# A change to a kernel

A Trainium2 kernel in raw Bass. Each change is traced through the code before it is run; then its result is given, and at the end why.

## The inputs

From the reference program:

~~~python
kernel_name = 'mk_xattn_seq_d2_seqx_r4_a7b5fe'
~~~

The reference program's inputs, by name, type and shape:

~~~text
x: float32 [16, 128, 512]
ctx_2048: float32 [16, 128, 512]
mask_1x1xSxS2_fc1: float32 [1, 1, 128, 128]
mask_Bx1xSxS2_ff1: float32 [16, 1, 128, 128]
mask_BxS2_bf1: bool [16, 128]
L0_xattn_ln1_s: float32 [512]
L0_xattn_ln1_b: float32 [512]
L0_xattn_w_qkv: float32 [512, 1536]
L0_xattn_b_qkv: float32 [1536]
L0_xattn_w_ao: float32 [512, 512]
L0_xattn_b_ao: float32 [512]
L0_xattn_ln2_s: float32 [512]
L0_xattn_ln2_b: float32 [512]
L0_xattn_w_q: float32 [512, 512]
L0_xattn_b_q: float32 [512]
L0_xattn_w_kv: float32 [512, 1024]
L0_xattn_b_kv: float32 [1024]
L0_xattn_w_co: float32 [512, 512]
L0_xattn_b_co: float32 [512]
L0_xattn_ln3_s: float32 [512]
L0_xattn_ln3_b: float32 [512]
L0_xattn_w1: float32 [512, 2048]
L0_xattn_b1: float32 [2048]
L0_xattn_w2: float32 [2048, 512]
L0_xattn_b2: float32 [512]
L1_xattn_Wq: float32 [512, 512]
L1_xattn_Wk: float32 [512, 512]
L1_xattn_Wv: float32 [512, 512]
L1_xattn_Wo: float32 [512, 512]
L1_xattn_ln_gamma: float32 [512]
L1_xattn_ln_beta: float32 [512]
L1_xattn_gate: float32 [1]
~~~

## The kernel

This version passes the check below. Parts that the changes do not touch are left out, as marked.

~~~python
from collections import namedtuple
from contextlib import ExitStack
import concourse.bass as bass
from concourse import mybir
NB, T, H = 16, 128, 512
NH, HD = 16, 32
KC = H // 128
GB = 2
GT = GB * T
NG = NB // GB
FF = 4 * H
NPAIR = FF // 256
# ... lines 13 to 17 left out
A, B, D = 0, 1, 2
# ... lines 19 to 31 left out
Step = namedtuple("Step", "phase b prev ends units fill weight ahead")
# ... lines 33 to 38 left out
def attention_steps(phase):
    steps = []
    for b in range(NB):
        odd, q = b % 2, b // 2
        fill, units = None, [None] * 3
# ... lines 44 to 59 left out
        if b < 12 or (phase == A and b < 14):
            units = [(phase, q + 1, 3 * odd + i) for i in range(3)]
        elif phase == A:
            units = [(B, 0, 3 * odd + i) for i in range(3)]
        elif b < 14:
            units = [(phase, 7, (0, 4)[odd]), (phase, 7, (1, 5)[odd]), None]
        elif phase == B:
            units = [None, (phase, 7, (2, 3)[odd]), None]
        else:
            units = [(phase, 7, (2, 3)[odd]), None, None]
        weight = None if phase == D or (phase == B and b >= 14) else (b // 4 + (4, 8)[phase], b % 4)
        steps.append(Step(phase, b, b > 0 or phase == B, b > 1 or phase == B, units, fill, weight, None))
    return steps
STEPS = [attention_steps(p) for p in (A, B, D)]
for _p in (A, B, D):
    _next = STEPS[_p][1:] + (STEPS[B][:1] if _p == A else [])
    STEPS[_p] = [s._replace(ahead=n.fill) for s, n in zip(STEPS[_p], _next)] + STEPS[_p][len(_next):]
FILLS = ([ln_fill(0, 0, 0), ln_fill(0, 1, 1)] + [s.fill for p in (A, B) for s in STEPS[p] if s.fill]
         + [mlp_fill(q) for q in range(1, NG)] + [ln_fill(3, 0, 1), raw_fill(D, 0, 0), ln_fill(3, 1, 1)]
         + [s.fill for s in STEPS[D] if s.fill])
BEFORE = dict(zip(FILLS[1:], FILLS))
STEP_FILLS = ({s.fill for p in (A, B, D) for s in STEPS[p] if s.fill} | {ln_fill(3, 1, 1)}) - {FILLS[2]}
CHUNKS = [(u, c) for u in (2, 0, 1, 3) for c in range(KC)]
CHUNKS += [_s.weight for _s in STEPS[A] + STEPS[B] if _s.weight]
# ... lines 84 to 101 left out
for _s in STEPS[A] + STEPS[B]:
# ... lines 103 to 113 left out
for _p in (A, B, D):
    if _p == D:
        _ORDER += [(D, 0, n) for n in range(6)]
    _ORDER += [u for s in STEPS[_p] for u in s.units if u]
HALF_COUNT = {u: n + 1 for n, u in enumerate(_ORDER)}
PLACE = {u: n for p in (A, B, D) for s in STEPS[p] for n, u in enumerate(s.units) if u}
# ... lines 120 to 130 left out
def build(nc, x, enc, mask_a, mask_b, mask_d, weights, columns, rows, gate, ident_in, out):
# ... lines 132 to 134 left out
    with ExitStack() as ctx:
# ... lines 136 to 168 left out
        ps = ctx.enter_context(nc.psum_tensor("psum", [128, 8, 512], f32))
        S_BANK, F_BANK, T_BANK, U_BANK = 0, 2, 4, 6
        spread = nc.dram_tensor("row_sums_spread", (4, KC * T), f32, kind="Internal").ap()
        xs = [x] + [nc.dram_tensor(f"stream{n}", (NB * T, H), f32, kind="Internal").ap() for n in (1, 2, 3)] + [out]
# ... lines 173 to 200 left out
        s_rc = sem("row_sums_out")
# ... lines 202 to 209 left out
        s_th = sem("tanh")
        s_wlod = sem("w_lo_by_dve")
        s_stat = sem("ln_statistics")
        s_xhat = sem("normalised")
        s_fhi = sem("fill_hi")
        s_rlo = sem("raw_fill_lo")
        s_mba = sem("mask_bias_of_a")
        s_mb = sem("mask_bias_made")
        s_mb2 = sem("mask_bias_inf")
        s_masked = sem("masked")
        s_max = sem("row_max")
        s_rt = sem("row_sum_inverse")
        s_rq = sem("last_row_sum_inverse")
        s_scaled = sem("last_rows_scaled")
        s_cx = sem("ctx_normalised")
        s_ptd = sem("probT_by_dve")
        s_clo = sem("ctx_lo")
        s_v = sem("v_out")
        s_x = sem("stream_updated")
        s_in = sem("tanh_argument")
        s_gy = sem("gelu_twice")
        s_ghi = sem("gelu_hi")
        s_glo = sem("gelu_lo")
        s_power = sem("minus_half_set")
        s_rstd0 = sem("ln_rstd_of_first_tile")
        s_wlo = sem("w_lo")
        s_rstd = sem("ln_rstd")
        s_flo = sem("fill_lo")
        s_biased = sem("biased")
        s_resb = sem("residual_plus_bias")
        heads = lambda v: v.rearrange("p (h n) -> p h n", n=T)
        hidden_x, hidden_w = (v[:, :, :, :].rearrange("p g c n -> p (g c n)") for v in (qT, kT))
        hx = lambda n: hidden_x[:, 512 * (n % 4):512 * (n % 4) + 512]
        hw = lambda n: hidden_w[:, 512 * (n % 4):512 * (n % 4) + 512]
        slot_of = lambda unit: unit % SLOTS
# ... lines 245 to 251 stand in the diff
            return F_BANK if fill in STEP_FILLS else T_BANK
        def source(fill):
            if fill.ln is None:
                return enc if fill.phase == B else xs[3]
            return (x, xs[1], xs[2], enc)[fill.ln]
        def bias_row(name):
            return rows[ROW[name]:ROW[name] + 1, :].to_broadcast([128, H])
        def sp_program():
            def load_tiles(fill):
                was = BEFORE.get(fill)
                for t in range(GB):
                    if was:
                        if was.ln is None:
                            sp.wait_ge(s_fr, 2 * was.n + t + 1)
                        else:
                            sp.wait_ge(s_flo, 2 * was.n + t + 1)
                    dst = lnx[:, t, :]
                    src = source(fill)[bass.ds(fill.q * GT + t * T, T), :]
                    sp.dma_start(dst, src).then_inc((s_rawx if fill.ln is None else s_lnx)[t], 16)
            def load_chunk(chunk):
                buf, n = STAGE_OF[chunk]
                if n > 1:
                    was = STAGED[buf][n - 2]
                    if was in LO_COUNT_DVE:
                        sp.wait_ge(s_wlod, LO_COUNT_DVE[was])
                    else:
                        sp.wait_ge(s_wlo, LO_COUNT[was])
                sp.dma_start(raw[:, buf, :], weights[chunk[0], chunk[1], :, :]).then_inc(s_raw[buf], 16)
            def load_residual(slot, n, stream, row):
                if n > 0:
                    sp.wait_ge(s_store[slot], 16 * n)
                sp.dma_start(res[:, slot, :], xs[stream][bass.ds(row * T, T), :]).then_inc(s_res[slot], 16)
            def store_residual(slot, count, stream, row):
                sp.wait_ge(s_x, count)
                sp.dma_start(xs[stream][bass.ds(row * T, T), :], res[:, slot, :]).then_inc(s_store[slot], 16)
# ... lines 287 to 310 left out
            def step(st):
                g = item(st)
                if st.ends and g not in (2, 34):
                    store_stream(g - 3)
                if st.ends:
# ... lines 316 to 322 left out
                if st.prev:
# ... lines 324 to 347 left out
            for st in STEPS[A]:
# ... lines 349 to 353 left out
            for st in STEPS[B]:
# ... lines 355 to 394 left out
            load_tiles(STEPS[D][0].fill)
            for st in STEPS[D]:
# ... lines 397 to 404 left out
        def pe_program():
            def half_out(phase, q, n):
                name, half = HALVES[phase][n]
                if name != "v":
                    pe.wait_ge(s_qk, qk_count(phase, q, n))
                elif phase == D:
                    pe.wait_ge(s_va, 2 * q + half + 1)
                else:
                    pe.wait_ge(s_v, 16 * phase + 2 * q + half + 1)
            def project(phase, q, n, bank, parts=(0, 1)):
                name, half = HALVES[phase][n]
                unit = UNITS[phase][name]
                slot = slot_of(unit)
                buf = q % 2 if phase == A else int((name == "q") == (phase == B))
                if 0 in parts:
                    last = half if name == "v" else 1
                    if phase == A:
                        pe.wait_ge(s_flo, 2 * ln_fill(0, q, 0).n + last + 1)
                    elif phase == B and name != "q":
                        pe.wait_ge(s_rlo, 2 * raw_fill(B, q, 0).n + last + 1)
                    elif phase == B:
                        pe.wait_ge(s_flo, 2 * ln_fill(1, q, 0).n + last + 1)
                    elif name != "q":
                        pe.wait_ge(s_flo, 2 * ln_fill(3, q, 0).n + last + 1)
                    else:
                        pe.wait_ge(s_rlo, 2 * raw_fill(D, q, 0).n + last + 1)
                    if q == 0:
                        if (unit, KC - 1) in LO_COUNT_DVE:
                            pe.wait_ge(s_wlod, LO_COUNT_DVE[unit, KC - 1])
                        else:
                            pe.wait_ge(s_wlo, LO_COUNT[unit, KC - 1])
                        if unit == 1:
                            pe.wait_ge(s_wlod, LO_COUNT_DVE[1, 1])
                for part in parts:
                    if name == "v":
                        tok = slice(T * half, T * half + T)
                        for c in range(2 * part, 2 * part + 2):
                            for i, (a, w) in enumerate(((xhi, whi), (xhi, wlo), (xlo, whi))):
                                mm = pe.matmul(ps[:, bank, :], a[:, buf, c, tok], w[:, slot, c, :],
                                               start=c == 0 and i == 0, stop=c == KC - 1 and i == 2)
                    else:
                        o = slice(128 * (2 * half + part), 128 * (2 * half + part) + 128)
                        for c in range(KC):
                            for i, (w, a) in enumerate(((whi, xhi), (whi, xlo), (wlo, xhi))):
                                mm = pe.matmul(ps[:, bank, GT * part:GT * part + GT], w[:, slot, c, o], a[:, buf, c, :],
                                               start=c == 0 and i == 0, stop=c == KC - 1 and i == 2)
                if 1 in parts:
                    mm.then_inc(s_half, 1)
            def scores(g, before):
# ... lines 454 to 456 left out
                    pe.wait_ge(s_masked, 2 * g)
                if before:
                    fill_out(before)
                if g == 32:
                    pe.wait_ge(s_x, 48)
                tk = slice(T * half, T * half + T)
                for c in range(KC):
                    for j in range(4):
                        r = slice(32 * j, 32 * j + 32)
                        mm = pe.matmul(ps[:, S_BANK + j, T * c:T * c + T], qT[r, gp, c, tk], kT[r, gp, c, tk],
                                       start=True, stop=True)
                mm.then_inc(s_scores, 1)
            def fill_out(fill):
                if fill.ln is None:
                    pe.wait_ge(s_rlo, 2 * fill.n + 2)
                else:
                    pe.wait_ge(s_y, fill.n + 1)
            def transpose_prob(g, c, before):
                bank = T_BANK + c % 2
                if g == 47:
                    pe.wait_ge(s_scaled, c + 1)
                else:
                    pe.wait_ge(s_exp, 4 * g + c + 1)
                if c >= 2:
                    if c % 2 == 0:
                        pe.wait_ge(s_pta, 2 * g + 1)
                    else:
                        pe.wait_ge(s_ptd, 2 * g + 1)
                elif before:
                    fill_out(before)
                else:
                    pe.wait_ge(s_cx, 2 * (g - 1) + c + 1)
                for j in range(4):
                    s = T * (4 * c + j)
                    mm = pe.transpose(ps[:, bank, T * j:T * j + T], prob[:, g % 2, s:s + T], ident[:, :])
# ... lines 492 to 499 stand in the diff
                    pe.wait_ge(s_x, g - 1 if g < 32 else g + 15)
                pe.transpose(ps[0:NH, row_sum_bank(g), 0:T], rtotal[:, g % 2, :], ident[:, :]).then_inc(s_r, 1)
            def row_sums_out(g):
                pe.wait_ge(s_rc, g + 1)
            def times_v(g):
                phase, q, gp, half = g // 16, (g % 16) // 2, (g // 2) % 2, g % 2
                pe.wait_ge(s_pta, 2 * g + 2)
                pe.wait_ge(s_ptd, 2 * g + 2)
                if phase == D:
                    pe.wait_ge(s_va, 2 * q + half + 1)
                else:
                    pe.wait_ge(s_v, 16 * phase + 2 * q + half + 1)
                for c in range(KC):
                    for j in range(4):
                        h = 4 * c + j
                        mm = pe.matmul(ps[32 * j:32 * j + 32, T_BANK + c // 2, T * c:T * c + T], vv[:, gp, half, h * HD:h * HD + HD],
                                       prob[:, g % 2, T * h:T * h + T], start=True, stop=True)
                    mm.then_inc(s_pv, 1)
            def fill_transpose(fill, before):
                if fill == ln_fill(3, 1, 1):
                    pe.wait_ge(s_x, 32 + 2 * (NG - 1))
                elif fill in STEP_FILLS:
                    pe.wait_ge(s_masked, 2 * before + 2)
                elif isinstance(before, Fill):
                    fill_out(before)
                elif before is not None:
                    pe.wait_ge(s_cx, 2 * before + 2)
                for t in range(GB):
                    if fill.ln is None:
                        pe.wait_ge(s_rawx[t], 16 * (fill.n + 1))
                    else:
                        pe.wait_ge(s_xhat, 2 * fill.n + t + 1)
                    for c in range(KC):
                        mm = pe.transpose(ps[:, fill_bank(fill) + t, 128 * c:128 * c + 128], lnx[:, t, 128 * c:128 * c + 128], ident[:, :])
                    mm.then_inc(s_fr if fill.ln is None else s_ft, 1)
            def project_out(g):
                slot = slot_of(UNITS[g // 16]["o"])
# ... lines 537 to 547 left out
            def w1(p, halves=(0, 1)):
                g, jp = divmod(p, NPAIR)
                unit, bank, gp = W1_UNIT[jp // 2], U_BANK + hidden_bank(p), (g + 1) % 2
# ... lines 551 to 564 left out
                    mm.then_inc(s_h, 1)
            def w2(p):
                g, j = divmod(p, NPAIR)
                unit, gb = W2_UNIT[j // 2], gelu_buffer(p)
                slot = slot_of(unit)
                pe.wait_ge(s_glo, p + 1)
                if g == 0 and j % 2 == 0:
                    pe.wait_ge(s_wlo, LO_COUNT[unit, KC - 1])
                for t in range(GB):
                    acc = 2 * (1 - g % 2) + t
                    if j == 0:
                        if g == 0:
                            pe.wait_ge(s_masked, 64)
                        elif g > 1:
                            pe.wait_ge(s_x, 32 + 2 * (g - 2) + t + 1)
                    n = 0
                    for e in range(2):
                        tok = slice(GT * e + T * t, GT * e + T * t + T)
                        for a, w in ((chi, whi), (chi, wlo), (clo, whi)):
                            mm = pe.matmul(ps[:, acc, :], a[:, gb, tok], w[:, slot, 2 * (j % 2) + e, :],
                                           start=j == 0 and n == 0, stop=j == NPAIR - 1 and n == 5)
                            n += 1
                mm.then_inc(s_w2, 1)
            def w1_bank_free(p):
                if p == 0:
                    half_out(B, 7, 4)
                elif p < 5:
                    pe.wait_ge(s_hx, p)
                elif p == 5:
                    pe.wait_ge(s_x, 32)
                else:
                    pe.wait_ge(s_hx, p - 1)
            def step(i, st):
                phase, b = st.phase, st.b
# ... lines 599 to 604 stand in the diff
                    scores(g, ln_fill(3, 1, 1))
                else:
                    scores(g, was.fill if was and was.fill in STEP_FILLS else None)
# ... lines 608 to 614 stand in the diff
                if st.prev:
                    row_sums(g - 1)
                    transpose_prob(g - 1, 0, {1: FILLS[2], 33: raw_fill(D, 0, 0)}.get(g))
# ... lines 618 to 625 stand in the diff
                    transpose_prob(g - 1, 2, None)
# ... lines 627 to 633 stand in the diff
                    half_out(*st.units[1])
                    project_out(g - 2)
            def last_steps_of_b():
                for b in (14, 15):
# ... lines 638 to 643 stand in the diff
                    transpose_prob(g - 1, 0, None)
                    transpose_prob(g - 1, 1, None)
                    row_sums_out(g - 1)
                    project(*unit, U_BANK + 1)
                    transpose_prob(g - 1, 2, None)
                    transpose_prob(g - 1, 3, None)
                    w1_bank_free(2 * b - 27)
                    w1(2 * b - 27)
                    half_out(*unit)
                    project_out(g - 2)
                times_v(30)
                w2(0)
                row_sums(31)
                transpose_prob(31, 0, None)
                transpose_prob(31, 1, None)
                row_sums_out(31)
                project_out(30)
                transpose_prob(31, 2, None)
                transpose_prob(31, 3, None)
                w1_bank_free(4)
                w1(4)
                times_v(31)
                w2(1)
                project_out(31)
# ... lines 668 to 678 stand in the diff
                row_sums_out(45)
                project_out(44)
                times_v(45)
                scores(47, None)
                half_out(D, 7, 2)
                project(D, 7, 3, U_BANK)
                row_sums(46)
                transpose_prob(46, 0, None)
                transpose_prob(46, 1, None)
                row_sums_out(46)
                project_out(45)
                transpose_prob(46, 2, None)
                transpose_prob(46, 3, None)
                times_v(46)
                transpose_prob(47, 0, None)
                transpose_prob(47, 1, None)
                half_out(D, 7, 3)
                project_out(46)
                transpose_prob(47, 2, None)
                transpose_prob(47, 3, None)
                times_v(47)
                project_out(47)
            def warm_up(times):
                for k in range(times):
                    pe.transpose(ps[:, U_BANK + 1, 128 * (k % 4):128 * (k % 4) + 128], ident[:, :], ident[:, :])
            def first_values():
                def product(t, a, w, c, first, last):
                    return pe.matmul(ps[:, U_BANK + t, :], a[:, 0, c, T * t:T * t + T], w[:, 2, c, :], start=first, stop=last)
                for t in range(GB):
                    pe.wait_ge(s_fhi, t + 1)
                    for c in range(KC):
                        if t == 0:
                            pe.wait_ge(s_whi, HI_COUNT[2, c])
                        product(t, xhi, whi, c, c == 0, False)
# ... lines 713 to 730 left out
            half_out(A, 0, 4)
            project(A, 0, 0, U_BANK)
            half_out(A, 0, 5)
            project(A, 0, 1, U_BANK + 1)
            fill_transpose(FILLS[1], FILLS[0])
            half_out(A, 0, 0)
            project(A, 0, 2, U_BANK)
            half_out(A, 0, 1)
            project(A, 0, 3, U_BANK + 1)
            for phase in (A, B):
                for i, st in enumerate(STEPS[phase]):
                    if phase == A and i == 0:
                        half_out(A, 0, 2)
                        half_out(A, 0, 3)
# ... lines 745 to 764 left out
            project(D, 0, 0, U_BANK)
            w2(NG * NPAIR - 1)
            pe.wait_ge(s_hx, NG * NPAIR)
            project(D, 0, 1, U_BANK + 1)
            fill_transpose(ln_fill(3, 1, 1), None)
            for n in range(2, 6):
                half_out(D, 0, n - 2)
                project(D, 0, n, U_BANK + n % 2)
            half_out(D, 0, 4)
            half_out(D, 0, 5)
            for i, st in enumerate(STEPS[D]):
# ... lines 776 to 778 left out
        def act_program():
# ... lines 780 to 800 left out
            def qk_out(phase, q, n):
                name, half = HALVES[phase][n]
                gp, bank = q % 2, U_BANK + unit_bank(phase, q, n)
# ... lines 804 to 818 left out
            def v_out(q, n):
                half = HALVES[D][n][1]
                bank = U_BANK + unit_bank(D, q, n)
                turn = 16 + q
                act.wait_ge(s_half, half_count(D, q, n))
                act.wait_ge(s_pv, 4 * (2 * (turn - 2) + half + 1))
                act.activation(vv[:, q % 2, half, :], ps[:, bank, :], ACT.Copy).then_inc(s_va, 1)
            def half_out(phase, q, n):
                if HALVES[phase][n][0] != "v":
                    qk_out(phase, q, n)
                elif phase == D:
                    v_out(q, n)
# ... lines 831 to 844 left out
            def row_sums_out(g):
                act.wait_ge(s_r, g + 1)
                if g:
                    act.wait_ge(s_rst, 16 * g)
                act.activation(rsumT[:, :], ps[0:NH, row_sum_bank(g), 0:T], ACT.Copy).then_inc(s_rc, 1)
# ... lines 850 to 877 left out
                for t in range(GB):
                    src = ps[:, fill_bank(fill) + t, :].rearrange("p (c n) -> p c n", c=KC)
                    act.wait_ge(s_fr, 2 * fill.n + t + 1)
                    if t == 0:
                        inputs_free(fill)
                    act.activation(xhi[:, fill.buf, :, T * t:T * t + T], src, ACT.Copy).then_inc(s_rhi, 1)
            def fill_out(fill):
                if fill.ln is None:
                    fill_hi(fill)
                else:
                    fill_scale(fill)
            def tanh(p):
                act.wait_ge(s_in, p + 1)
                act.activation(hw(p), hw(p), ACT.Tanh, scale=GELU_A * GELU_C).then_inc(s_th, 1)
            def hidden_out(p):
                jp, bank = p % NPAIR, U_BANK + hidden_bank(p)
                act.wait_ge(s_h, p + 1)
                if p == 0:
                    act.wait_ge(s_scores, 30)
                elif p == 2:
                    act.wait_ge(s_scores, 32)
                elif p >= 4:
                    act.wait_ge(s_gy, p - 3)
                for e in range(2):
                    col = COL["b1"] + 2 * jp + e
                    ins = act.activation(hx(p)[:, GT * e:GT * e + GT], ps[:, bank, GT * e:GT * e + GT], ACT.Identity,
                                         bias=cols[:, col:col + 1])
                ins.then_inc(s_hx, 1)
                act.wait_ge(s_hx, p + 1)
                if p >= 4:
                    act.wait_ge(s_glo, p - 3)
                act.activation(hw(p), hx(p), ACT.Square).then_inc(s_sq, 1)
            def step(st):
                g = item(st)
# ... lines 912 to 934 stand in the diff
                if g == 1:
                    split(STEPS[A][0].weight)
                if st.weight and g:
                    split(st.weight)
            def last_steps_of_b():
                for b in (14, 15):
                    g = 16 + b
                    context_hi(g - 2, 0)
                    context_hi(g - 2, 1)
                    for chunk in LATE[b][:3]:
                        split(chunk)
                    row_sums_out(g - 1)
                    prob_out(g - 1, 0)
                    hidden_out(2 * b - 28)
                    exps(g, 0)
                    prob_out(g - 1, 2)
                    exps(g, 1)
                    hidden_out(2 * b - 27)
                    exps(g, 2)
                    exps(g, 3)
                    split(LATE[b][3])
                    tanh(b - 14)
                context_hi(30, 0)
                context_hi(30, 1)
                for chunk in LATE[NB][:2]:
                    split(chunk)
                row_sums_out(31)
                prob_out(31, 0)
                tanh(2)
                split(LATE[NB][2])
                prob_out(31, 2)
                split(LATE[NB][3])
                hidden_out(4)
                context_hi(31, 0)
                context_hi(31, 1)
            def last_steps_of_d():
                context_hi(44, 0)
                context_hi(44, 1)
                row_sums_out(45)
# ... lines 974 to 977 left out
                half_out(D, 7, 2)
# ... lines 979 to 982 left out
                row_sums_out(46)
                prob_out(46, 0)
                exps(47, 0)
                half_out(D, 7, 3)
# ... lines 987 to 991 left out
                exps(47, 3)
                prob_out(47, 0)
                prob_out(47, 2)
                context_hi(47, 0)
                context_hi(47, 1)
            act.wait_ge(s_power, 1)
            act.activation(gatec[:, 1:2], power[:, 0:1], ACT.Tanh).then_inc(s_table, 1)
            act.wait_ge(s_first, 32)
            for c in range(KC):
                split((2, c))
            act.wait_ge(s_ft, 2)
            for c in range(KC):
                cs = slice(128 * c, 128 * c + 128)
                ins = act.activation(lnx[:, 1, cs], ps[:, T_BANK + 1, cs], ACT.Identity,
                                     bias=cols[:, COL["ln1_b"] + c:COL["ln1_b"] + c + 1],
                                     scale=cols[:, COL["ln1_s"] + c:COL["ln1_s"] + c + 1])
            ins.then_inc(s_y, 1)
            for u in (0, 1):
                whole = prob[:, u, :].rearrange("p (c n) -> p c n", c=KC)
                act.wait_ge(s_start[u], 16)
                for c in range(KC):
                    act.activation(whi[:, u, c, :], whole[:, c, :], ACT.Copy).then_inc(s_whi, 1)
            half_out(A, 0, 0)
            half_out(A, 0, 1)
            fill_scale(FILLS[1])
            half_out(A, 0, 2)
            half_out(A, 0, 3)
            for c in range(KC):
                split((3, c))
            act.wait_ge(s_const, 48)
            act.wait_ge(s_table, 1)
            act.activation(gatec[:, 1:2], gatec[:, 0:1], ACT.Tanh).then_inc(s_tanh, 1)
            for phase in (A, B):
                for st in STEPS[phase]:
# ... lines 1026 to 1034 stand in the diff
                hidden_out(p)
                if jp == (5 if g == 0 else 4):
                    fill_scale(mlp_fill(g + 1) if g < NG - 1 else ln_fill(3, 0, 1))
                if (g, jp) == (0, 6):
                    for c in range(KC):
                        split((15, c))
                if g == NG - 1 and jp in LAST_SPLITS:
                    unit, c = LAST_SPLITS[jp]
                    split((unit, c))
                    split((unit, c + 1))
            fill_hi(raw_fill(D, 0, 0))
            tanh(NG * NPAIR - 1)
            half_out(D, 0, 0)
            half_out(D, 0, 1)
            fill_scale(ln_fill(3, 1, 1))
            for n in range(2, 6):
                half_out(D, 0, n)
            for c in range(KC):
                split((19, c))
            for st in STEPS[D]:
                if st.b < 14:
                    step(st)
            last_steps_of_d()
        def dve_program():
            def split(chunk):
                unit, c = chunk
                slot = slot_of(unit)
                buf, n = STAGE_OF[chunk]
                dve.wait_ge(s_whi, HI_COUNT[chunk])
                dve.tensor_tensor(wlo[:, slot, c, :], raw[:, buf, :], whi[:, slot, c, :].bitcast(f32),
                                  ALU.subtract).then_inc(s_wlod, 1)
            def statistics(fill):
                n = fill.n
                for t in range(GB):
# ... lines 1069 to 1146 left out
            def inverse_sums(g):
                par = g % 2
                dve.wait_ge(s_exp, 4 * g + 4)
                if g >= 2:
                    dve.wait_ge(s_r, g - 1)
                dve.reciprocal(rtotal[:, par, :].rearrange("p (j c) -> p c j", c=KC),
                               total[:, par, :].rearrange("p (c j) -> p c j", j=4)).then_inc(s_rt, 1)
# ... lines 1154 to 1166 left out
            def v_out(phase, q, n):
                name, half = HALVES[phase][n]
                if name != "v" or phase == D:
                    return
                bank = U_BANK + unit_bank(phase, q, n)
                turn = 8 * phase + q
                dve.wait_ge(s_half, half_count(phase, q, n))
                if turn >= 2:
                    dve.wait_ge(s_pv, 4 * (2 * (turn - 2) + half + 1))
                if phase == B and q == 0:
                    dve.wait_ge(s_row, 16)
                dve.tensor_tensor(vv[:, q % 2, half, :], ps[:, bank, :], brow[:, ROW_SLOT["AB"[phase] + "_v"], :],
                                  ALU.add).then_inc(s_v, 1)
            def stream(g):
                par = g % 2
                dve.wait_ge(s_o, g + 1)
                if g // 16 == D:
                    dve.wait_ge(s_res[par], 16 * (g // 2 + 1 + 8))
                    dve.scalar_tensor_tensor(res[:, par, :], ps[:, out_bank(g), :], gatec[:, 1:2], res[:, par, :],
                                             ALU.mult, ALU.add).then_inc(s_x, 1)
                else:
                    dve.wait_ge(s_resb, g + 1)
                    dve.tensor_tensor(res[:, par, :], ps[:, U_BANK + 1, :], res[:, par, :], ALU.add).then_inc(s_x, 1)
            def gelu_hi(p):
                dve.wait_ge(s_th, p + 1)
                dve.scalar_tensor_tensor(hw(p), hw(p), 1.0, hx(p), ALU.add, ALU.mult).then_inc(s_gy, 1)
                dve.wait_ge(s_gy, p + 1)
                if p == 3:
                    dve.wait_ge(s_o, 32)
                elif p in (1, 2):
                    dve.wait_ge(s_w2, p)
                elif p:
                    dve.wait_ge(s_w2, p - 1)
                dve.tensor_scalar(chi[:, gelu_buffer(p), :], hw(p), 0.5, None, ALU.mult).then_inc(s_ghi, 1)
            def gelu_lo(p):
                dve.wait_ge(s_ghi, p + 1)
                dve.scalar_tensor_tensor(clo[:, gelu_buffer(p), :], hw(p), 0.5, chi[:, gelu_buffer(p), :].bitcast(f32),
                                         ALU.mult, ALU.subtract).then_inc(s_glo, 1)
            def tanh_argument(p):
                dve.wait_ge(s_sq, p + 1)
                dve.scalar_tensor_tensor(hw(p), hw(p), 1.0 / GELU_A, hx(p), ALU.add, ALU.mult).then_inc(s_in, 1)
            def mlp_out(g):
                for t in range(GB):
                    dve.wait_ge(s_w2, NPAIR * (g + 1))
                    dve.wait_ge(s_resb, 32 + 2 * g + t + 1)
                    dve.tensor_tensor(res[:, t, :], ps[:, 2 * (1 - g % 2) + t, :], res[:, t, :], ALU.add).then_inc(s_x, 1)
            def scale_rows(g, quarter):
                par = g % 2
                hs = slice(4 * quarter, 4 * quarter + 4)
                P = heads(prob[:, par, 512 * quarter:512 * quarter + 512])
                dve.wait_ge(s_exp, 4 * g + quarter + 1)
                if quarter == 0:
                    dve.wait_ge(s_r, g - 1)
                dve.reciprocal(rtotal[:, par, hs], total[:, par, hs]).then_inc(s_rq, 1)
                dve.wait_ge(s_rq, quarter + 1)
                dve.tensor_tensor(P, P, rtotal[:, par, hs].unsqueeze(2).to_broadcast([128, 4, T]), ALU.mult).then_inc(s_scaled, 1)
            def step(st):
                phase, b, g = st.phase, st.b, item(st)
                if st.ends:
                    context(g - 2, 0)
# ... lines 1227 to 1234 stand in the diff
                    context_lo(g - 2, 1)
                if st.prev:
                    prob_out(g - 1, 1)
                v_out(*st.units[0])
                row_max(g, 0)
                if st.fill and st.fill.ln is None:
                    fill_split(st.fill)
                row_max(g, 1)
                if st.fill and st.fill.ln is not None:
                    fill_split(st.fill)
# ... lines 1245 to 1255 stand in the diff
                for b in (14, 15):
                    g = 16 + b
                    context(g - 2, 0)
                    context(g - 2, 1)
                    make_mask_bias(g)
                    mask_scores(g, 0)
                    mask_scores(g, 1)
                    inverse_sums(g - 1)
                    context_lo(g - 2, 0)
                    context_lo(g - 2, 1)
                    prob_out(g - 1, 1)
                    row_max(g, 0)
                    row_max(g, 1)
                    prob_out(g - 1, 3)
                    v_out(B, 7, b - 12)
                    if b == 15:
                        gelu_hi(0)
                        gelu_lo(0)
                    tanh_argument(b - 14)
                    stream(g - 2)
                context(30, 0)
                context(30, 1)
                inverse_sums(31)
                context_lo(30, 0)
                context_lo(30, 1)
                prob_out(31, 1)
                tanh_argument(2)
                gelu_hi(1)
                gelu_lo(1)
                stream(30)
                prob_out(31, 3)
                tanh_argument(3)
                context(31, 0)
                context(31, 1)
                context_lo(31, 0)
# ... lines 1291 to 1298 stand in the diff
                make_mask_bias(46)
                mask_scores(46, 0)
                row_max(46, 0)
                mask_scores(46, 1)
                row_max(46, 1)
                inverse_sums(45)
                context_lo(44, 0)
                context_lo(44, 1)
                prob_out(45, 1)
                prob_out(45, 3)
                make_mask_bias(47)
                stream(44)
                context(45, 0)
                context(45, 1)
                mask_scores(47, 0)
                row_max(47, 0)
                mask_scores(47, 1)
                row_max(47, 1)
                inverse_sums(46)
                context_lo(45, 0)
                context_lo(45, 1)
                prob_out(46, 1)
                scale_rows(47, 0)
                stream(45)
                prob_out(46, 3)
                scale_rows(47, 1)
                context(46, 0)
                context(46, 1)
                context_lo(46, 0)
                context_lo(46, 1)
                prob_out(47, 1)
                scale_rows(47, 2)
                scale_rows(47, 3)
                stream(46)
# ... lines 1333 to 1335 left out
                stream(47)
# ... lines 1337 to 1359 left out
            first_hi(0)
            for c in range(KC):
                if c == 2:
                    dve.wait_ge(s_y, 1)
                    first_hi(1)
                dve.wait_ge(s_raw[c], 16)
                dve.wait_ge(s_whi, HI_COUNT[2, c])
                dve.tensor_tensor(wlo[:, 2, c, :], raw[:, c, :], whi[:, 2, c, :].bitcast(f32), ALU.subtract).then_inc(s_wlod, 1)
            whole = prob[:, 0, :].rearrange("p (c n) -> p c n", c=KC)
            for c in range(KC):
                dve.wait_ge(s_whi, HI_COUNT[0, c])
                dve.wait_ge(s_start[0], 16)
                dve.tensor_tensor(wlo[:, 0, c, :], whole[:, c, :], whi[:, 0, c, :].bitcast(f32), ALU.subtract).then_inc(s_wlod, 1)
            dve.wait_ge(s_avrow, 16)
            v_out(A, 0, 4)
            v_out(A, 0, 5)
            statistics(FILLS[1])
            normalise(FILLS[1])
            whole = prob[:, 1, :].rearrange("p (c n) -> p c n", c=KC)
            dve.wait_ge(s_start[1], 16)
            for c in range(2):
                dve.wait_ge(s_whi, HI_COUNT[1, c])
                dve.tensor_tensor(wlo[:, 1, c, :], whole[:, c, :], whi[:, 1, c, :].bitcast(f32), ALU.subtract).then_inc(s_wlod, 1)
            dve.wait_ge(s_const, 48)
            dve.tensor_scalar(mbias[:, 0, :], msk[:, 0, :], 1.0, 10000.0, ALU.subtract, ALU.mult).then_inc(s_mba, 1)
            fill_split(FILLS[1])
            statistics(FILLS[2])
            normalise(FILLS[2])
            dve.wait_ge(s_tanh, 1)
            dve.wait_ge(s_wlo, LO_COUNT[1, KC - 1])
            for phase in (A, B):
                for st in STEPS[phase]:
                    if phase == A or st.b < 14:
                        step(st)
# ... lines 1394 to 1401 stand in the diff
                if jp == (6 if g == 0 else 5):
                    gelu_lo(p - 1)
                    tanh_argument(p)
                else:
                    tanh_argument(p)
                    gelu_lo(p - 1)
                fill = mlp_fill(g + 1) if g < NG - 1 else ln_fill(3, 0, 1)
                if jp == 1:
                    mlp_out(g - 1)
                if jp == 2:
                    statistics(fill)
                if jp == 3:
                    normalise(fill)
                if jp == (5 if g == 0 else 4):
                    fill_split(fill)
                if g == NG - 1 and jp in LAST_SPLITS:
                    unit, c = LAST_SPLITS[jp]
                    split((unit, c))
                    split((unit, c + 1))
            gelu_hi(NG * NPAIR - 1)
            gelu_lo(NG * NPAIR - 1)
            fill_split(raw_fill(D, 0, 0))
            statistics(ln_fill(3, 1, 1))
            mlp_out(NG - 1)
            normalise(ln_fill(3, 1, 1))
            fill_split(ln_fill(3, 1, 1))
            for st in STEPS[D]:
                if st.b < 14:
                    step(st)
            last_steps_of_d()
        def pool_program():
            def split(chunk):
                unit, c = chunk
                slot = slot_of(unit)
# ... lines 1436 to 1470 left out
            def step(st):
# ... lines 1472 to 1477 left out
                if st.ends and phase != D:
# ... lines 1479 to 1483 left out
                if g == 1:
                    split(STEPS[A][0].weight)
# ... lines 1486 to 1521 left out
            for phase in (A, B):
                for st in STEPS[phase]:
# ... lines 1524 to 1547 left out
            for st in STEPS[D]:
# ... lines 1549 to 1584 left out
~~~

## The check

Each version is built for the chip and then run in the instruction-level simulator with its race detector on. The run must end, and the outputs must be finite and agree with the reference within bounds. A version can fail by a data race, a semaphore race, a deadlock, NaN or inf, wrong values, a read of memory that it has not written, or a refusal by the build. The simulator fills memory that was never written with NaN and refuses most reads of bytes that still belong to an earlier tile.

## Change 1, to the kernel above

~~~diff
--- before.py
+++ after.py
@@ -245,7 +245,9 @@
         def item(st):
             return 16 * st.phase + st.b
         def row_sum_bank(g):
-            return U_BANK if g in (0, 32) else U_BANK + 1
+            return U_BANK if sums_late(g) else U_BANK + 1
+        def sums_late(g):
+            return g in (0, 28, 32, 44)
         def out_bank(g):
             return U_BANK if g == 47 else U_BANK + 1
         def fill_bank(fill):
@@ -492,8 +494,8 @@
                 mm.then_inc(s_tr, 1)
             def row_sums(g):
                 pe.wait_ge(s_rt, g + 1)
-                if g in (0, 32):
-                    half_out(g // 16, 1, 3)
+                if sums_late(g):
+                    half_out(*STEPS[g // 16][g % 16 + 1].units[0])
                 elif g in (1, 33):
                     half_out(g // 16, 1, 4)
                 else:
@@ -599,6 +601,7 @@
                 g = item(st)
                 steps = STEPS[phase]
                 was = steps[i - 1] if i else (STEPS[A][-1] if phase == B else None)
+                late = sums_late(g - 1)
                 if st.ends:
                     times_v(g - 2)
                 if g == 32:
@@ -608,7 +611,7 @@
                 if was and (was.units[2] or was.units[0]):
                     half_out(*(was.units[2] or was.units[0]))
                 project(*st.units[0], U_BANK)
-                if st.prev and not st.ends:
+                if late:
                     project(*st.units[1], U_BANK + 1)
                 if g == 0:
                     fill_transpose(st.fill, FILLS[1])
@@ -618,8 +621,8 @@
                     transpose_prob(g - 1, 1, {1: FILLS[2], 33: raw_fill(D, 0, 0)}.get(g))
                 if st.fill and g:
                     fill_transpose(st.fill, g)
-                if st.ends or not st.prev:
-                    if st.ends:
+                if not late:
+                    if st.prev:
                         row_sums_out(g - 1)
                     project(*st.units[1], U_BANK + 1)
                 if st.prev:
@@ -627,7 +630,7 @@
                     transpose_prob(g - 1, 3, None)
                 if st.units[2]:
                     half_out(*st.units[0])
-                    if st.prev and not st.ends:
+                    if late:
                         row_sums_out(g - 1)
                     project(*st.units[2], U_BANK)
                 if st.ends:
@@ -638,6 +641,8 @@
                     g, unit = 16 + b, (B, 7, b - 12)
                     times_v(g - 2)
                     scores(g, mlp_fill(0) if b == 14 else None)
+                    if b == 14:
+                        row_sums_out(28)
                     w1_bank_free(2 * b - 28)
                     w1(2 * b - 28)
                     row_sums(g - 1)
@@ -668,11 +673,11 @@
             def last_steps_of_d():
                 times_v(44)
                 scores(46, None)
+                row_sums_out(44)
+                project(D, 7, 2, U_BANK)
                 row_sums(45)
                 transpose_prob(45, 0, None)
                 transpose_prob(45, 1, None)
-                half_out(D, 7, 4)
-                project(D, 7, 2, U_BANK)
                 transpose_prob(45, 2, None)
                 transpose_prob(45, 3, None)
                 half_out(D, 7, 5)
@@ -912,23 +917,29 @@
                 if st.ends:
                     context_hi(g - 2, 0)
                     context_hi(g - 2, 1)
+                late = sums_late(g - 1)
+                if st.prev and not late:
+                    row_sums_out(g - 1)
                 half_out(*st.units[0])
-                if st.prev and not st.ends:
+                if late and not st.ends:
                     half_out(*st.units[1])
+                if late:
+                    row_sums_out(g - 1)
                 if st.prev:
-                    row_sums_out(g - 1)
                     prob_out(g - 1, 0)
                 if st.fill:
                     fill_out(st.fill)
-                if not st.prev:
+                if not st.prev or not st.units[2]:
                     half_out(*st.units[1])
                 exps(g, 0)
-                if st.ends:
+                if not st.prev:
+                    half_out(*st.units[2])
+                if st.ends and st.units[2]:
                     half_out(*st.units[1])
                 if st.prev:
                     prob_out(g - 1, 2)
                 exps(g, 1)
-                if st.units[2]:
+                if st.prev and st.units[2]:
                     half_out(*st.units[2])
                 exps(g, 2)
                 exps(g, 3)
@@ -1026,9 +1037,9 @@
                     if phase == A or st.b < 14:
                         step(st)
             last_steps_of_b()
+            tanh(3)
             split((13, 2))
             split((13, 3))
-            tanh(3)
             for p in range(5, NG * NPAIR):
                 g, jp = divmod(p, NPAIR)
                 tanh(p - 1)
@@ -1227,8 +1238,10 @@
                     context(g - 2, 1)
                 make_mask_bias(g)
                 mask_scores(g, 0)
+                if st.ends:
+                    inverse_sums(g - 1)
                 mask_scores(g, 1)
-                if st.prev:
+                if st.prev and not st.ends:
                     inverse_sums(g - 1)
                 if st.ends:
                     context_lo(g - 2, 0)
@@ -1245,11 +1258,11 @@
                 if st.prev:
                     prob_out(g - 1, 3)
                 v_out(*st.units[1])
+                if st.units[2]:
+                    v_out(*st.units[2])
                 if st.ahead and st.ahead.ln is not None:
                     statistics(st.ahead)
                     normalise(st.ahead)
-                if st.units[2]:
-                    v_out(*st.units[2])
                 if st.ends:
                     stream(g - 2)
             def last_steps_of_b():
@@ -1291,8 +1304,10 @@
                 context_lo(31, 1)
                 gelu_hi(2)
                 gelu_lo(2)
+                stream(31)
+                gelu_hi(3)
+                gelu_lo(3)
                 tanh_argument(4)
-                stream(31)
             def last_steps_of_d():
                 context(44, 0)
                 context(44, 1)
@@ -1394,8 +1409,6 @@
             last_steps_of_b()
             statistics(mlp_fill(1))
             normalise(mlp_fill(1))
-            gelu_hi(3)
-            gelu_lo(3)
             for p in range(5, NG * NPAIR):
                 g, jp = divmod(p, NPAIR)
                 gelu_hi(p - 1)
~~~

### Trace

1. Hunks in diff order.
   - `row_sum_bank` / `sums_late`: items 28 and 44 now put their row sums in `U_BANK` (bank 6) instead of bank 7.
   - `row_sums`: late items wait for `half_out` of the next step's `units[0]`. Items 28 and 44 leave the `s_x` branch.
   - PE `step`: `late` replaces the `st.prev`/`st.ends` tests that place `project(*st.units[1], U_BANK + 1)` and `row_sums_out`.
   - PE `last_steps_of_b`: `row_sums_out(28)` is added at b == 14.
   - PE `last_steps_of_d`: `row_sums_out(44)` is added, `project(D, 7, 2, U_BANK)` moves ahead of `row_sums(45)`, and `half_out(D, 7, 4)` goes.
   - ACT `step`: `row_sums_out` and the `half_out` calls are reordered.
   - ACT after `last_steps_of_b`: `tanh(3)` goes ahead of two splits.
   - DVE `step`: `inverse_sums` moves between the two masks when `st.ends`, and `v_out(units[2])` moves ahead of the statistics.
   - DVE `last_steps_of_b`: `stream(31)`, `gelu_hi(3)` and `gelu_lo(3)` now precede `tanh_argument(4)`.

2. Does the new index in `row_sums` give the old units? For g=0, `STEPS[0][1].units[0]` is (A,1,3). For g=32 it is (D,1,3). Both equal the old constants. For g=28 it is (B,7,1) and for g=44 it is (D,7,1), the units projected into bank 6 in steps 29 and 45. The bank 6 write of `row_sums` is therefore behind the copy-out of bank 6.

3. PE step 1 (g=1): `late` is true through `sums_late(0)`, so `units[1]` is projected early, as before, since `st.prev and not st.ends` held there. Step 33 behaves the same through `sums_late(32)`. Steps 0 and 32 are not late, have no `prev`, and project late without `row_sums_out`. A middle step such as g=10 keeps `row_sums(9)`, then `row_sums_out(9)`, then `units[1]`. Steps 29 and 45 are the ones whose place changes.

4. Step 29 on PE (B, b=13, units (B,7,1), (B,7,5), None). The order is now `times_v(27)`, `scores(29, ...)`, `half_out(B,7,0)`, `project(B,7,1,U_BANK)`, `project(B,7,5,U_BANK + 1)`, then `row_sums(28)`. What last used bank 7? Step 28 ended with `half_out(*st.units[1])` and `project_out(26)`. Item 26 has `out_bank(26)` = bank 7, and DVE's `stream(26)` reads it: `dve.tensor_tensor(res[:, par, :], ps[:, U_BANK + 1, :], ...)`, raising `s_x` to 27. Before the change PE met `pe.wait_ge(s_x, g - 1 ...)` inside `row_sums(28)`, value 27, before it projected `units[1]`. That wait is now skipped for g=28, and the project stands ahead of `row_sums` altogether.

5. Does another wait on PE cover `stream(26)`? DVE's step 28 runs `context(26)`, the masks of 28, `inverse_sums(27)`, `context_lo(26)`, `prob_out(27, 1)`, `row_max`, `prob_out(27, 3)`, `v_out(*st.units[1])`, then any statistics, and `stream(26)` last. A covering wait must depend on something DVE does after that end.
   - `times_v(27)`: `s_pta` and `s_ptd` at 56 come from the probability copies of item 27, in ACT's step 28 and earlier in DVE's step 28. `s_v` at 16 + 2*5 + 1 + 1 = 28 is a value of projection q=5, earlier still.
   - `scores(29)`: `s_masked` at 58 is met by `mask_scores(28, 1)`, before `stream(26)`.
   - `fill_out(before)`, if taken, waits on a fill's `s_y` or `s_rlo`; a fill of step 28 is handled ahead of `stream(26)`.
   - `half_out(B,7,0)`: `s_qk`, which follows the copy of bank 6 out.
   - `project(B,7,5)`: `s_rlo` for `raw_fill(B,7,0)`, an earlier fill. Its weight waits are only for q == 0, and the function has no `s_x` wait.
   The bodies of `qk_out` and the opening lines of `scores` are left out, but none of the printed waits reaches 27 on `s_x`.

6. Could a later wait rescue it? `row_sums(28)` waits `s_rt` at 29, raised by `inverse_sums(28)` in DVE's step 29, which follows `stream(26)` on the DVE queue. It comes after `project(B,7,5)` has been issued, too late. PE's FIFO matmul order gives nothing about DVE. So the first matmul of (B,7,5), with `start=True`, can overwrite bank 7 while DVE still reads the result of item 26. The Trainium skill's page on PSUM says a TensorE write and a VectorE read in the same bank and quadrant need a semaphore between them, and that the hardware does not arbitrate.

7. Does step 45 repeat this? `project_out(42)` in step 44 writes bank 7 and `stream(42)` reads it, raising `s_x` to 32 + 16 + 11 = 59. The old wait was g + 15 = 59 for g=44. It is gone as well, and `project(D,7,5,U_BANK + 1)` precedes `row_sums(44)`. Its printed waits are `s_rlo` for `raw_fill(D,7,0)`, plus `s_masked` at 90, `s_pta`, `s_ptd`, `s_va` and `s_qk`. None follows `stream(42)`. The same gap exists there.

8. Is bank 6 safe after item 28? `row_sums_out(28)` waits `s_rc` at 29 before `w1(0)`; `half_out(B,7,4)` in `w1_bank_free(0)` is already satisfied. For item 44, `row_sums_out(44)` precedes `project(D,7,2,U_BANK)`. `row_sums(45)` uses bank 7 and waits `s_x` at 60, `stream(43)`. `half_out(D,7,4)` was already waited on in step 44. These close.

9. Does the ACT order deadlock? In step 29 ACT does `half_out(B,7,1)`, then `row_sums_out(28)`. PE's `row_sums(28)` needs that copy and `inverse_sums(28)`, which needs the exps of 28 from ACT's step 28 and `mask_scores(29, 0)` from scores already issued. In ordinary steps ACT's `row_sums_out(g-1)` goes ahead of `half_out(units[0])`; PE's `row_sums(g-1)` waits there on `s_rt` and `s_x`, not on that half. No cycle shows.

10. GELU moves: `gelu_hi(3)` needs `s_th` 4 from `tanh(3)`, which follows `hidden_out(4)` and `context_hi(31, ...)`, fed by `s_gy` 1, `s_glo` 1 and DVE's earlier `context(31, ...)`. It also needs `s_o` 32, which `stream(31)` has already waited for. `tanh_argument(4)` follows; `hidden_out(5)` comes after. No loop appears.

11. Forecast: nothing printed suggests a build refusal or a hang. The first fault to be met should be in step 29, with bank 7 rewritten by `project(B,7,5)` unordered with `stream(26)`; step 45 has the same gap. The gap stands whatever the timing, so a race detector should report it ahead of any wrong value. The remaining doubt is an unseen wait in the left-out lines.

Verdict before the run: it fails with a data race (chance of passing: 10 in 100).

### Result

The version failed with a data race.

~~~text
PsumBankConflict: PSUM bank conflict (core 0): DVE READ(psum) and the earlier PE WRITE(psum) both use PSUM bank 7, partitions 0-31, and nothing orders them: the earlier instruction is PE instruction #3826 and engine DVE is only synchronized with PE instructions through #3762.
Prior Instruction I-5763 :  PE Matmult out=[dt.float32@psum_set+3584:[[4096, 128], [1, 256]]] in=[dt.float32r@inputs_lo_set+1536:[[2048, 128], [1, 256]], dt.float32r@weights_hi_set+9472:[[16384, 128], [1, 128]]] start_tensor_calc=False stop_tensor_calc=False tile_size=(128, 128) tile_position=(0, 0) 
Current Instruction I-15642 : DVE TensorTensor wait:S[residual_plus_bias]>=27 out=[dt.float32@residual_set:[[1024, 128], [1, 512]]] in=[dt.float32@psum_set+3584:[[4096, 128], [1, 512]], dt.float32@residual_set:[[1024, 128], [1, 512]]] op=AluOpType.add  update:S[stream_updated]++1
~~~

## Trying a fix

Steps 4 and 5 found it. Bank 7 is `psum_set+3584`; `residual_plus_bias` at 27 marks `stream(26)`; PE #3826 is a matmul of `project(B,7,5)`. `project` in late steps 29 and 45 needs `s_x` at 27 and 59 first.

~~~diff
--- before.py
+++ after.py
@@ -613,4 +613,6 @@
                 project(*st.units[0], U_BANK)
                 if late:
+                    if st.ends:
+                        pe.wait_ge(s_x, g - 2 if g < 32 else g + 14)
                     project(*st.units[1], U_BANK + 1)
                 if g == 0:
~~~

In step 29 the wait is for 27, raised by `stream(26)`; in step 45 it is for 59, raised by `stream(42)`. Steps 1 and 33 have no `ends` and skip it. The old `row_sums` waited for the same counts after `project(*st.units[0], U_BANK)`, and DVE reaches both streams without work from that later step, so no cycle is expected. The early projection and the bank 6 row sums remain. A fault in the reordered ACT or DVE parts may still be hidden. Chance of passing: 86 in 100.

The patched version passed the check.

The run confirms the wait for step 29: PE's write to bank 7 now follows `stream(26)`. The wait at 59 in step 45 mends the same gap and passed with it, but was not tested alone. The patched version was not run on a chip. The patch cures the fault with the counts that the old `row_sums` used. The early projection keeps its place before `row_sums`. The bank 6 row sums stay.

## Why change 1 failed

The rule is the Trainium skill's, in its PSUM page: a TensorE write and a VectorE read of one bank and quadrant need a semaphore, and the hardware does not arbitrate. A chip could therefore collide or read overwritten sums, depending on timing (not run). In the passing kernel `pe.wait_ge(s_x, g - 1 ...)` stood in `row_sums`, before `project(*st.units[1], U_BANK + 1)`, and protected DVE's read of bank 7 in `stream(26)`. Change 1 took items 28 and 44 out of the branch with that wait and moved the projection ahead of `row_sums`.

The trace in hindsight. The forecast was right. Steps 4 to 6 decided it; the result confirms step 29. False:
- Steps 2, 4 and 9, "(B,7,1)" and "(D,7,1)": for b = 13, `(0, 4)[odd]` gives (B,7,4) and (D,7,4).
- Step 5, "the masks of 28, `inverse_sums(27)`": it now runs between the two masks. "`s_rlo` for `raw_fill(B,7,0)`": the message's offset gives input buffer 1, which in phase B means name "q", so the wait is `s_flo` for `ln_fill(1,7,0)`.
- Step 8, "already waited on in step 44": `row_sums(44)` in step 45 waits `half_out(D,7,4)`.

Step 7's `s_rlo` rests on the left-out `HALVES`. The doubt over unseen waits is settled for step 29.

To carry over. When a write to a PSUM bank moves ahead of a call that held a wait, or that call loses the wait in one branch, find which earlier accesses of the bank by other engines that wait covered and check that they are still ordered before the new write.
